# Depthwise-conv kernel with fused group norm: startup DMA order, load-ahead steps, GpSimd halo copy, and a shorter normalisation chain on VectorE

A Trainium2 kernel in raw Bass, reviewed for correctness before it was run.

## The reference

~~~python
import numpy as np
import jax
import jax.numpy as jnp
def _softmax(x, axis=-1):
    return jax.nn.softmax(x, axis=axis)
def _gelu(x):
    return jax.nn.gelu(x, approximate=True)
def _silu(x):
    return jax.nn.silu(x)
def _sigmoid(x):
    return jax.nn.sigmoid(x)
def _layernorm(x, axis=-1, eps=1e-5):
    m = jnp.mean(x, axis=axis, keepdims=True)
    v = jnp.var(x, axis=axis, keepdims=True)
    return (x - m) / jnp.sqrt(v + eps)
def _scatter_add(tgt, idx, src, axis=0):
    return tgt.at[idx].add(src)
def _segment_sum(src, seg, n):
    return jax.ops.segment_sum(src, seg, n)
kernel_name = 'mk_conv_preact_d1_conv_nchw384_6276e6'
def setup_inputs(seed: int = 0):
    np.random.seed(seed)
    _w = jnp.asarray
    def _rec_inputs():
        import jax
        import jax.numpy as jnp
        _gk = jax.random.key(seed)
        x = -0.0001476 + 0.9999 * jax.random.normal(jax.random.fold_in(_gk, 1), (32, 384, 56, 56), jnp.float32)
        return x
    x = _rec_inputs()
    def _L0_conv_setup():
        import jax, jax.numpy as jnp
        import numpy as np
        C = 384
        def dwconv(x, w, pad_h, pad_w, stride=(1, 1)):
            return jax.lax.conv_general_dilated(x, w, window_strides=stride, padding=((pad_h, pad_h), (pad_w, pad_w)), dimension_numbers=('NCHW', 'OIHW', 'NCHW'), feature_group_count=C)
        key = jax.random.key(seed)
        ks = jax.random.split(key, 12)
        f = lambda k, shape: jax.random.normal(k, shape, dtype=jnp.float32) * 0.05
        return {'x': jax.random.normal(ks[0], (32, C, 56, 56), dtype=jnp.float32), 'w77': f(ks[1], (C, 1, 7, 7)), 'b77': f(ks[2], (C,)), 'w53': f(ks[3], (C, 1, 5, 3)), 'b53': f(ks[4], (C,)), 'w35': f(ks[5], (C, 1, 3, 5)), 'b35': f(ks[6], (C,)), 'w7w': f(ks[7], (C, 1, 1, 7)), 'w7h': f(ks[8], (C, 1, 7, 1)), 'w5w': f(ks[9], (C, 1, 1, 5)), 'w5h': f(ks[10], (C, 1, 5, 1))}
    _L0_conv_all = _L0_conv_setup()
    _L0_conv_in = {k: v for k, v in _L0_conv_all.items() if k in ('w77', 'b77', 'w53', 'b53', 'w35', 'b35', 'w7w', 'w7h', 'w5w', 'w5h', )}
    del _L0_conv_all
    return {
        "x": x,
        "L0_conv_w77": _L0_conv_in["w77"],
        "L0_conv_b77": _L0_conv_in["b77"],
        "L0_conv_w53": _L0_conv_in["w53"],
        "L0_conv_b53": _L0_conv_in["b53"],
        "L0_conv_w35": _L0_conv_in["w35"],
        "L0_conv_b35": _L0_conv_in["b35"],
        "L0_conv_w7w": _L0_conv_in["w7w"],
        "L0_conv_w7h": _L0_conv_in["w7h"],
        "L0_conv_w5w": _L0_conv_in["w5w"],
        "L0_conv_w5h": _L0_conv_in["w5h"],
    }
def reference(x, L0_conv_w77, L0_conv_b77, L0_conv_w53, L0_conv_b53, L0_conv_w35, L0_conv_b35, L0_conv_w7w, L0_conv_w7h, L0_conv_w5w, L0_conv_w5h):
    import jax
    import jax.numpy as jnp
    def _L0_conv_ref(x, w77, b77, w53, b53, w35, b35, w7w, w7h, w5w, w5h):
        import jax, jax.numpy as jnp
        import numpy as np
        C = 384
        def dwconv(x, w, pad_h, pad_w, stride=(1, 1)):
            return jax.lax.conv_general_dilated(x, w, window_strides=stride, padding=((pad_h, pad_h), (pad_w, pad_w)), dimension_numbers=('NCHW', 'OIHW', 'NCHW'), feature_group_count=C)
        bias = (b77 + b53 + b35)[None, :, None, None]
        out = dwconv(x, w77, 3, 3) + dwconv(x, w53, 2, 1) + dwconv(x, w35, 1, 2) + dwconv(dwconv(x, w7w, 0, 3), w7h, 3, 0) + dwconv(dwconv(x, w5w, 0, 2), w5h, 2, 0) + bias
        return out
    def _gn(v, G=32, eps=1e-5):
        B_, C_, H_, W_ = v.shape
        g = v.reshape(B_, G, C_ // G, H_, W_)
        m = jnp.mean(g, axis=(2, 3, 4), keepdims=True)
        s = jnp.var(g, axis=(2, 3, 4), keepdims=True)
        return ((g - m) / jnp.sqrt(s + eps)).reshape(v.shape)
    def _ln_c(v, eps=1e-6):
        m = jnp.mean(v, axis=1, keepdims=True)
        s = jnp.var(v, axis=1, keepdims=True)
        return (v - m) / jnp.sqrt(s + eps)
    def _ln_t(v, eps=1e-5):
        m = jnp.mean(v, axis=-1, keepdims=True)
        s = jnp.var(v, axis=-1, keepdims=True)
        return (v - m) / jnp.sqrt(s + eps)
    def _to_tokens(v):
        B_, C_, H_, W_ = v.shape
        return v.reshape(B_, C_, H_ * W_).transpose(0, 2, 1)
    def _from_tokens(t, like):
        B_, C_, H_, W_ = like.shape
        return t.transpose(0, 2, 1).reshape(B_, C_, H_, W_)
    x = x + _L0_conv_ref(_gn(x), L0_conv_w77, L0_conv_b77, L0_conv_w53, L0_conv_b53, L0_conv_w35, L0_conv_b35, L0_conv_w7w, L0_conv_w7h, L0_conv_w5w, L0_conv_w5h)
    return x
_drawn_inputs = setup_inputs
def setup_inputs(seed=0):
    import zlib
    import numpy as np
    out = dict(_drawn_inputs(seed))
    spreads = {}
    factors = {'L0_conv_w7w': 3.654, 'L0_conv_w7h': 3.761, 'L0_conv_w5w': 4.756, 'L0_conv_w5h': 4.898}
    for name, (base, spread) in spreads.items():
        noise = np.random.default_rng([zlib.crc32(name.encode()), seed]).standard_normal(out[name].shape)
        drawn = base * np.exp(spread * noise) if base else spread * noise
        out[name] = jnp.asarray(drawn.astype(out[name].dtype))
    for name, factor in factors.items():
        out[name] = (out[name] * factor).astype(out[name].dtype)
    return out
~~~

## The kernel before

This version passed the check below.

~~~python
import concourse.bass as bass
from concourse import mybir
from contextlib import ExitStack
def kernel_body(nc: bass.Bass, x, w77, b77, w53, b53, w35, b35, w7w, w7h, w5w, w5h, out):
    fp32 = mybir.dt.float32
    fp16 = mybir.dt.float16
    ALU = mybir.AluOpType
    ACT = mybir.ActivationFunctionType
    AX = mybir.AxisListType
    B, C, H, W = x.shape
    P = 128
    GROUPS = 32
    CG = C // GROUPS
    Q = P // B
    ROWS = H // Q
    PIX = ROWS * W
    TW = 8
    NT = W // TW
    HR = ROWS // 2
    GAP = P - HR * TW
    PAD = 3
    TAPS = 2 * PAD + 1
    OW = TW + 2 * PAD
    OR = ROWS + 2 * PAD
    BAND = OR * OW
    HALF = W // 2
    BANK = 512
    SEG = 4 * TW
    HALO_AT = {(False, 0): (0, 0), (False, 1): (0, SEG), (True, 0): (P - SEG, P - SEG), (True, 1): (P - SEG, P - 2 * SEG)}
    CB = C // P
    CHUNK = 4
    NCH = CG // CHUNK
    LOAD_AT = (5, 6, 7, 8)
    XRING = 4
    STAT = 448
    NSTAT = CG * PIX // STAT
    PER_STEP = 2
    EARLY = 7
    N_EARLY = (CG - EARLY) * PER_STEP
    LATE = (NSTAT - N_EARLY) // PER_STEP
    VAR_AT = LATE + 3
    MATS_AT = {8: (1, 0), 0: (0, 1), 4: (0, 2)}
    EPS = 1e-5
    XSCALE = 256.0
    KSCALE = 16384.0
    taps_strip = nc.dram_tensor("taps_strip", [C * 2 * BAND + BAND], fp16, kind="Internal").ap()
    chan_dram = nc.dram_tensor("chan_dram", [2, C], fp32, kind="Internal").ap()
    stats_dram = nc.dram_tensor("stats_dram", [P, 3], fp32, kind="Internal").ap()
    ctx = ExitStack()
    with ctx:
        def sb(name, shape, dt):
            return ctx.enter_context(nc.sbuf_tensor(name, shape, dt))
        def sem(name):
            return ctx.enter_context(nc.semaphore(name))
        xin = sb("xin", [P, XRING, CG, PIX], fp32)
        xnorm = sb("xnorm", [P, 3, NT * P], fp32)
        xT = sb("xT", [P, 2, 2, NT * P], fp16)
        halo = sb("halo", [P, 2, NT * P], fp16)
        band = sb("band", [P, CG, 2, BAND], fp16)
        edge = sb("edge", [P, CG, 2, 2, PAD * OW], fp16)
        y = sb("y", [P, 2, PIX], fp32)
        chan = sb("chan", [P, 2, C], fp32)
        norm = sb("norm", [P, 2, 2], fp32)
        bns = sb("bns", [P, NSTAT, 6], fp32)
        triple = sb("triple", [P, 3], fp32)
        quad = sb("quad", [P, Q, 3], fp32)
        mv = sb("mv", [P, 2], fp32)
        tmp = sb("tmp", [P, 4], fp32)
        root = sb("root", [P, 1], fp32)
        pace = sb("pace", [P, 1], fp32)
        ones = sb("ones", [P, NT], fp16)
        ident = sb("ident", [P, P], fp32)
        k77 = sb("k77", [P, CB, TAPS, TAPS], fp32)
        k53 = sb("k53", [P, CB, 5, 3], fp32)
        k35 = sb("k35", [P, CB, 3, 5], fp32)
        k7w = sb("k7w", [P, CB, 7], fp32)
        k7h = sb("k7h", [P, CB, 7], fp32)
        k5w = sb("k5w", [P, CB, 5], fp32)
        k5h = sb("k5h", [P, CB, 5], fp32)
        tail = sb("tail", [1, BAND], fp16)
        bia = sb("bia", [P, 3, CB], fp32)
        outer7 = sb("outer7", [P, CB, 7, 7], fp32)
        outer5 = sb("outer5", [P, CB, 5, 5], fp32)
        kabs = sb("kabs", [P, CB, TAPS * TAPS], fp32)
        kmax = sb("kmax", [P, CB], fp32)
        krec = sb("krec", [P, CB], fp32)
        chcol = sb("chcol", [P, 2, CB], fp32)
        strip = sb("strip", [P, CB, 2, BAND], fp16)
        tps = ctx.enter_context(nc.psum_tensor("tps", [P, 2, 2 * BANK], fp32))
        cps = ctx.enter_context(nc.psum_tensor("cps", [P, 2, 2, BANK], fp32))
        weights_loaded = sem("weights_loaded")
        strip_zeroed = sem("strip_zeroed")
        ident_zeroed = sem("ident_zeroed")
        ident_ready = sem("ident_ready")
        setup_step = sem("setup_step")
        strip_ready = sem("strip_ready")
        chcol_ready = sem("chcol_ready")
        strip_saved = sem("strip_saved")
        chan_saved = sem("chan_saved")
        chan_loaded = sem("chan_loaded")
        x_loaded = [sem(f"x_loaded{q}") for q in range(Q)]
        x_stored = [sem(f"x_stored{k}") for k in range(NCH)]
        band_loaded = [sem(f"band_loaded{k}") for k in range(NCH)]
        triple_ready = sem("triple_ready")
        triple_saved = sem("triple_saved")
        quad_loaded = sem("quad_loaded")
        stat_step = sem("stat_step")
        var_ready = sem("var_ready")
        root_ready = sem("root_ready")
        norm_ready = sem("norm_ready")
        xnorm_ready = sem("xnorm_ready")
        transposed = sem("transposed")
        lo_ready = sem("lo_ready")
        conv_done = sem("conv_done")
        y_ready = sem("y_ready")
        sum_done = sem("sum_done")
        hi_ready = sem("hi_ready")
        halo_zeroed = sem("halo_zeroed")
        edge_zeroed = sem("edge_zeroed")
        band_zeroed = sem("band_zeroed")
        xnorm_zeroed = sem("xnorm_zeroed")
        halo_above = sem("halo_above")
        halo_rest = sem("halo_rest")
        edge_ready = sem("edge_ready")
        N_STAT_STEPS = 8
        def x_block(dram, g, q, k, chunk):
            return bass.AP(dram.tensor, (g * CG + k) * H * W + q * PIX,
                           [[C * H * W, B], [H * W, chunk], [1, PIX]])
        def x_slot(g, q, k, chunk):
            return xin[q * B:(q + 1) * B, bass.ds(g % XRING, 1), k:k + chunk, :]
        def halo_copy(slot, part, below):
            src_p, dst_p = HALO_AT[below, part]
            dst = halo[dst_p:dst_p + SEG, slot, :].rearrange("p (t c) -> p t c", c=P)
            src = xT[src_p:src_p + SEG, slot, part, :].rearrange("p (t c) -> p t c", c=P)
            return (dst[:, :, 0:P - B], src[:, :, B:P]) if below else (dst[:, :, B:P], src[:, :, 0:P - B])
        block = ctx.enter_context(nc.Block())
        @block.sync
        def _(sp):
            small = [(k77[:, :, :, :], w77, 49), (k53[:, :, :, :], w53, 15), (k35[:, :, :, :], w35, 15),
                     (k7w[:, :, :], w7w, 7), (k7h[:, :, :], w7h, 7), (k5w[:, :, :], w5w, 5), (k5h[:, :, :], w5h, 5),
                     (bia[:, 0, :], b77, 1), (bia[:, 1, :], b53, 1), (bia[:, 2, :], b35, 1)]
            for dst, src, n in small:
                sp.dma_start(dst, bass.AP(src.tensor, 0, [[CB * n, P], [1, CB * n]])).then_inc(weights_loaded, 16)
            sp.wait_ge(strip_ready, 1)
            sp.wait_ge(strip_zeroed, 1)
            sp.dma_start(bass.AP(taps_strip.tensor, 0, [[CB * 2 * BAND, P], [1, CB * 2 * BAND]]),
                         strip[:, :, :, :]).then_inc(strip_saved, 16)
            sp.dma_start(bass.AP(taps_strip.tensor, C * 2 * BAND, [[BAND, 1], [1, BAND]]),
                         tail[:, :]).then_inc(strip_saved, 16)
            def load_band(g, k):
                n = CHUNK * 2 * BAND
                dst = band[:, k * CHUNK:(k + 1) * CHUNK, :, :].rearrange("p c a n -> p (c a n)")
                base = (g * CG + k * CHUNK) * 2 * BAND
                for p0, h0, rows in ((0, 0, HR), (GAP, HR, HR)):
                    sp.dma_start(dst[p0:p0 + rows * TW, :],
                                 bass.AP(taps_strip.tensor, base + h0 * OW,
                                         [[OW, rows], [1, TW], [1, n]])).then_inc(band_loaded[k], 16)
            def share_triples(g):
                sp.wait_ge(triple_ready, g + 1)
                sp.dma_start(bass.AP(stats_dram.tensor, 0, [[3, Q], [3 * Q, B], [1, 3]]),
                             triple[:, :]).then_inc(triple_saved, 16)
            def fetch_quads(g):
                sp.wait_ge(triple_saved, (g + 1) * 16)
                sp.dma_start(quad[:, :, :].rearrange("p q v -> p (q v)"),
                             bass.AP(stats_dram.tensor, 0, [[0, Q], [3 * Q, B], [1, 3 * Q]])).then_inc(quad_loaded, 16)
            def store(g, k):
                sp.wait_ge(sum_done, g * CG + (k + 1) * CHUNK + 2)
                for q in (0, 2, 1, 3):
                    sp.dma_start(x_block(out, g, q, k * CHUNK, CHUNK), x_slot(g, q, k * CHUNK, CHUNK)).then_inc(x_stored[k], 16)
            sp.wait_ge(strip_saved, 32)
            sp.wait_ge(band_zeroed, 1)
            for k in range(NCH):
                load_band(0, k)
            share_triples(0)
            fetch_quads(0)
            def steps(g, first):
                for k in range(NCH):
                    sp.wait_ge(conv_done, g * CG + (k + 1) * CHUNK + 2)
                    sp.wait_ge(band_loaded[k], (g + 1) * 32)
                    load_band(g + 1, k)
                    if not first:
                        sp.wait_ge(x_stored[k], g * (16 * Q))
                    store(g, k)
                    if k == 0:
                        share_triples(g + 1)
                        fetch_quads(g + 1)
            steps(0, True)
            with sp.Fori(1, GROUPS - 1) as g:
                steps(g, False)
            for k in range(NCH):
                sp.wait_ge(x_stored[k], (GROUPS - 1) * (16 * Q))
                store(GROUPS - 1, k)
            for k in range(NCH):
                sp.wait_ge(x_stored[k], GROUPS * (16 * Q))
        @block.gpsimd
        def _(pool):
            nc.gpsimd.memset(ident[:, :], 0.0).then_inc(ident_zeroed, 1)
            nc.gpsimd.memset(tail[:, :], 0.0)
            nc.gpsimd.memset(strip[:, :, :, :], 0.0).then_inc(strip_zeroed, 1)
            pool.wait_ge(ident_zeroed, 1)
            nc.gpsimd.affine_select(out=ident[:, :], in_=ident[:, :], compare_op=ALU.not_equal, fill=1.0,
                                    base=0, pattern=[[-1, P]], channel_multiplier=1).then_inc(ident_ready, 1)
            nc.gpsimd.memset(band[:, :, :, :], 0.0).then_inc(band_zeroed, 1)
            nc.gpsimd.memset(xnorm[:, :, :], 0.0).then_inc(xnorm_zeroed, 1)
            nc.gpsimd.memset(ones[:, :], 1.0)
            nc.gpsimd.memset(halo[:, :, :], 0.0).then_inc(halo_zeroed, 1)
            nc.gpsimd.memset(edge[:, :, :, :, :], 0.0).then_inc(edge_zeroed, 1)
            nc.gpsimd.memset(y[:, 1, 0:1], 0.0).then_inc(conv_done, 2)
            pool.wait_ge(halo_zeroed, 1)
            nc.gpsimd.memset(y[:, 0, 0:1], 0.0).then_inc(sum_done, 2)
            def from_above(n, slot):
                pool.wait_ge(hi_ready, n + 1)
                dst, src = halo_copy(slot, 0, False)
                one = ones[0:SEG, :].unsqueeze(2).to_broadcast([SEG, NT, P - B])
                nc.gpsimd.tensor_tensor(dst, src, one, ALU.mult).then_inc(halo_above, 1)
            def steps(g, last):
                for i in range(CG):
                    n = g * CG + i
                    if i + 1 < CG or not last:
                        from_above(n + 1, (i + 1) % 2)
                    pool.wait_ge(y_ready, n + 3)
                    xs = xin[:, bass.ds(g % XRING, 1), i, :].rearrange("p a n -> p (a n)")
                    nc.gpsimd.tensor_tensor(xs, xs, y[:, i % 2, :], ALU.add).then_inc(sum_done, 1)
            from_above(0, 0)
            with pool.Fori(0, GROUPS - 1) as g:
                steps(g, False)
            steps(GROUPS - 1, True)
        @block.scalar
        def _(act):
            def load(g, q, k, chunk):
                act.dma_start(x_slot(g, q, k, chunk), x_block(x, g, q, k, chunk)).then_inc(x_loaded[q], 16)
            def normalise(g, i, slot):
                xs = xin[:, bass.ds(g % XRING, 1), i, :].rearrange("p a (h t w) -> p (a t) h w", h=ROWS, w=TW)
                nrm = norm[:, bass.ds(g % 2, 1), :].rearrange("p a n -> p (a n)")
                tiles = xnorm[:, slot, ::-1]
                tiles = bass.AP(tiles.tensor, tiles.offset, [tiles.ap[0], [-P, NT], [-GAP, 2], [-1, HR * TW]])
                nc.scalar.activation(tiles, xs, ACT.Identity, bias=nrm[:, 1:2],
                                     scale=nrm[:, 0:1]).then_inc(xnorm_ready, 1)
            def high(slot):
                nc.scalar.activation(xT[:, slot, 0, :], tps[:, slot, 0:NT * P], ACT.Copy).then_inc(hi_ready, 1)
            for k in range(0, CG, CHUNK):
                for q in (0, 2, 1, 3):
                    if k:
                        act.wait_ge(x_loaded[q], 16 * (k // CHUNK))
                    load(0, q, k, CHUNK)
            for q in (0, 2, 1, 3):
                act.wait_ge(x_loaded[q], 16 * NCH)
                load(1, q, 0, CG)
            act.wait_ge(chcol_ready, 1)
            act.dma_start(bass.AP(chan_dram.tensor, 0, [[CB, P], [C, 2], [1, CB]]), chcol[:, :, :]).then_inc(chan_saved, 16)
            def standard_deviation(g):
                act.wait_ge(var_ready, g + 1)
                nc.scalar.activation(root[:, :], tmp[:, 0:1], ACT.Sqrt).then_inc(root_ready, 1)
            act.wait_ge(chan_saved, 16)
            act.dma_start(chan[:, :, :], bass.AP(chan_dram.tensor, 0, [[0, P], [1, 2 * C]])).then_inc(chan_loaded, 16)
            standard_deviation(0)
            act.wait_ge(norm_ready, 1)
            act.wait_ge(xnorm_zeroed, 1)
            act.wait_ge(transposed, 3)
            normalise(0, 0, 0)
            normalise(0, 1, 1)
            act.wait_ge(transposed, 4)
            act.wait_ge(conv_done, 2)
            high(0)
            act.wait_ge(chan_loaded, 16)
            def load_ahead(g, q):
                act.wait_ge(x_loaded[q], (g - 1 + NCH) * 16)
                load(g, q, 0, CG)
            def steps(g, last):
                for i in range(CG):
                    n = g * CG + i
                    if type(g) is int and g == 0:
                        if i < Q:
                            load_ahead(2, i)
                        elif i >= CG - Q:
                            load_ahead(3, i - (CG - Q))
                    elif i in LOAD_AT and not (type(g) is int and g + 3 >= GROUPS):
                        if i == LOAD_AT[0]:
                            for k in range(NCH):
                                act.wait_ge(x_stored[k], g * (16 * Q))
                        load_ahead(g + 3, LOAD_AT.index(i))
                    if i + 1 < CG or not last:
                        act.wait_ge(transposed, n + 5)
                        act.wait_ge(conv_done, n + 2)
                        high((i + 1) % 2)
                    if i + 2 < CG or not last:
                        act.wait_ge(transposed, n + 3)
                        if i + 2 < CG:
                            normalise(g, i + 2, (i + 2) % 3)
                        else:
                            act.wait_ge(norm_ready, g + 2)
                            normalise(g + 1, i + 2 - CG, (i + 2) % 3)
                    act.wait_ge(conv_done, n + 3)
                    act.wait_ge(sum_done, n + 1)
                    nc.scalar.activation(y[:, i % 2, :].rearrange("p (h a w) -> p a h w", h=ROWS, w=HALF),
                                         cps[:, i % 2, :, 0:ROWS * HALF].rearrange("p a (h w) -> p a h w", w=HALF),
                                         ACT.Identity, bias=chan[:, 1, bass.ds(n, 1)],
                                         scale=chan[:, 0, bass.ds(n, 1)]).then_inc(y_ready, 1)
                    if not last and i == VAR_AT:
                        standard_deviation(g + 1)
            steps(0, False)
            with act.Fori(1, GROUPS - 3) as g:
                steps(g, False)
            for g in range(GROUPS - 3, GROUPS):
                steps(g, g == GROUPS - 1)
        @block.vector
        def _(dve):
            done = [0]
            def link(ins):
                done[0] += 1
                ins.then_inc(setup_step, 1)
                dve.wait_ge(setup_step, done[0])
            nc.vector.memset(tmp[:, 0:1], 0.0).then_inc(lo_ready, 2)
            nc.vector.memset(tmp[:, 1:2], 0.0).then_inc(y_ready, 2)
            nc.vector.memset(tmp[:, 2:3], 0.0).then_inc(transposed, 3)
            link(nc.vector.memset(triple[:, 0:1], 1.0))
            dve.wait_ge(weights_loaded, 160)
            nc.vector.tensor_tensor(outer7[:, :, :, :], k7h[:, :, :].unsqueeze(3).to_broadcast([P, CB, 7, 7]),
                                    k7w[:, :, :].unsqueeze(2).to_broadcast([P, CB, 7, 7]), ALU.mult)
            link(nc.vector.tensor_tensor(outer5[:, :, :, :], k5h[:, :, :].unsqueeze(3).to_broadcast([P, CB, 5, 5]),
                                         k5w[:, :, :].unsqueeze(2).to_broadcast([P, CB, 5, 5]), ALU.mult))
            link(nc.vector.tensor_tensor(k77[:, :, 1:6, 2:5], k77[:, :, 1:6, 2:5], k53[:, :, :, :], ALU.add))
            link(nc.vector.tensor_tensor(k77[:, :, 2:5, 1:6], k77[:, :, 2:5, 1:6], k35[:, :, :, :], ALU.add))
            link(nc.vector.tensor_tensor(k77[:, :, :, :], k77[:, :, :, :], outer7[:, :, :, :], ALU.add))
            link(nc.vector.tensor_tensor(k77[:, :, 1:6, 1:6], k77[:, :, 1:6, 1:6], outer5[:, :, :, :], ALU.add))
            flat = k77[:, :, :, :].rearrange("p c a b -> p c (a b)")
            link(nc.vector.scalar_tensor_tensor(out=kabs[:, :, :], in0=flat, scalar=-1.0, in1=flat, op0=ALU.mult, op1=ALU.max))
            link(nc.vector.tensor_reduce(kmax[:, :], kabs[:, :, :], AX.X, ALU.max))
            link(nc.vector.tensor_scalar(kmax[:, :], kmax[:, :], 1e-30, None, ALU.max))
            link(nc.vector.reciprocal(krec[:, :], kmax[:, :]))
            link(nc.vector.tensor_scalar(krec[:, :], krec[:, :], KSCALE, None, ALU.mult))
            link(nc.vector.tensor_tensor(kabs[:, :, :], flat, krec[:, :].unsqueeze(2).to_broadcast([P, CB, 49]), ALU.mult))
            dve.wait_ge(strip_zeroed, 1)
            hi, lo = [strip[:, :, part, :].rearrange("p c (a b) -> p c a b", b=OW)[:, :, OR - TAPS:, OW - TAPS:]
                      for part in range(2)]
            scaled = kabs[:, :, :].rearrange("p c (a b) -> p c a b", b=TAPS)
            link(nc.vector.tensor_copy(hi, scaled))
            nc.vector.tensor_tensor(lo, scaled, hi, ALU.subtract).then_inc(strip_ready, 1)
            nc.vector.tensor_scalar(chcol[:, 0, :], kmax[:, :], 1.0 / (KSCALE * XSCALE), None, ALU.mult)
            link(nc.vector.tensor_tensor(bia[:, 0, :], bia[:, 0, :], bia[:, 1, :], ALU.add))
            nc.vector.tensor_tensor(chcol[:, 1, :], bia[:, 0, :], bia[:, 2, :], ALU.add).then_inc(chcol_ready, 1)
            def statistics(g, s):
                if type(g) is int and g == 0:
                    if s * STAT % (CHUNK * PIX) == 0:
                        for q in range(Q):
                            dve.wait_ge(x_loaded[q], 16 * (s * STAT // (CHUNK * PIX) + 1))
                elif s == 0:
                    for q in range(Q):
                        dve.wait_ge(x_loaded[q], (g + NCH) * 16)
                xg = xin[:, bass.ds(g % XRING, 1), :, :].rearrange("p a c n -> p (a c n)")
                return nc.vector.bn_stats(bns[:, s, :], xg[:, s * STAT:(s + 1) * STAT])
            def aggregate(g):
                dve.wait_ge(stat_step, N_STAT_STEPS * g + 1)
                nc.vector.memset(pace[:, :], 0.0)
                nc.vector.bn_aggr(triple[:, 1:3], bns[:, :, :].rearrange("p s v -> p (s v)")).then_inc(triple_ready, 1)
            ve, r0, u = tmp[:, 0:1], tmp[:, 1:2], tmp[:, 2:3]
            def variance(g):
                dve.wait_ge(quad_loaded, (g + 1) * 16)
                nc.vector.memset(pace[:, :], 0.0)
                nc.vector.bn_aggr(mv[:, :], quad[:, :, :].rearrange("p q v -> p (q v)")).then_inc(stat_step, 1)
                dve.wait_ge(stat_step, N_STAT_STEPS * g + 2)
                nc.vector.tensor_scalar(ve, mv[:, 1:2], EPS, None, ALU.add).then_inc(var_ready, 1)
            def finish_norm(g):
                step = N_STAT_STEPS * g + 2
                nrm = norm[:, bass.ds(g % 2, 1), :].rearrange("p a n -> p (a n)")
                dve.wait_ge(root_ready, g + 1)
                nc.vector.reciprocal(r0, root[:, :]).then_inc(stat_step, 1)
                dve.wait_ge(stat_step, step + 1)
                nc.vector.tensor_tensor(u, r0, r0, ALU.mult).then_inc(stat_step, 1)
                dve.wait_ge(stat_step, step + 2)
                nc.vector.tensor_tensor(u, u, ve, ALU.mult).then_inc(stat_step, 1)
                dve.wait_ge(stat_step, step + 3)
                nc.vector.tensor_scalar(u, u, -0.5 * XSCALE, 1.5 * XSCALE, ALU.mult, ALU.add).then_inc(stat_step, 1)
                dve.wait_ge(stat_step, step + 4)
                nc.vector.tensor_tensor(nrm[:, 0:1], r0, u, ALU.mult).then_inc(stat_step, 1)
                dve.wait_ge(stat_step, step + 5)
                nc.vector.tensor_tensor(u, mv[:, 0:1], nrm[:, 0:1], ALU.mult).then_inc(stat_step, 1)
                dve.wait_ge(stat_step, step + 6)
                nc.vector.tensor_scalar(nrm[:, 1:2], u, -1.0, None, ALU.mult).then_inc(norm_ready, 1)
            def low(n, slot):
                dve.wait_ge(hi_ready, n + 1)
                nc.vector.tensor_tensor(xT[:, slot, 1, :], tps[:, slot, 0:NT * P], xT[:, slot, 0, :],
                                        ALU.subtract).then_inc(lo_ready, 1)
            def halo_parts(n, slot):
                dst, src = halo_copy(slot, 0, True)
                nc.vector.tensor_copy(dst, src)
                dve.wait_ge(lo_ready, n + 3)
                dst, src = halo_copy(slot, 1, False)
                nc.vector.tensor_copy(dst, src)
                dst, src = halo_copy(slot, 1, True)
                nc.vector.tensor_copy(dst, src).then_inc(halo_rest, 1)
            def edge_matrices(g, k):
                dve.wait_ge(band_loaded[k], (g + 1) * 32)
                if not (type(g) is int and g == 0):
                    dve.wait_ge(conv_done, (g - 1) * CG + (k + 1) * CHUNK + 2)
                ch = slice(k * CHUNK, (k + 1) * CHUNK)
                top = (PAD + ROWS) * OW
                for below, m0 in ((False, top), (True, 0)):
                    src_p, lo_p = HALO_AT[below, 1]
                    m = band[src_p:src_p + SEG, ch, :, m0:m0 + PAD * OW]
                    nc.vector.tensor_copy(edge[src_p:src_p + SEG, ch, :, int(below), :], m)
                    ins = nc.vector.tensor_copy(edge[lo_p:lo_p + SEG, ch, 0, int(below), :], m[:, :, 0, :])
                ins.then_inc(edge_ready, 1)
            for s in range(NSTAT):
                last = statistics(0, s)
            last.then_inc(stat_step, 1)
            aggregate(0)
            variance(0)
            finish_norm(0)
            dve.wait_ge(edge_zeroed, 1)
            edge_matrices(0, 0)
            low(0, 0)
            dve.wait_ge(halo_zeroed, 1)
            halo_parts(0, 0)
            def steps(g):
                first = type(g) is int and g == 0
                more = [not (type(g) is int and g + ahead >= GROUPS) for ahead in range(3)]
                for i in range(CG):
                    if i == VAR_AT + 1 and more[1]:
                        finish_norm(g + 1)
                    if i + 1 < CG or more[1]:
                        low(g * CG + i + 1, (i + 1) % 2)
                        halo_parts(g * CG + i + 1, (i + 1) % 2)
                    if i in MATS_AT and more[MATS_AT[i][0]]:
                        edge_matrices(g + MATS_AT[i][0], MATS_AT[i][1])
                    if i == VAR_AT and more[1]:
                        variance(g + 1)
                    if i <= LATE and more[1]:
                        n = NSTAT // LATE if first else PER_STEP
                        start = i * n + (0 if first else N_EARLY)
                        for s in range(start, min(start + n, NSTAT)):
                            last = statistics(g + 1, s)
                        if i == LATE:
                            last.then_inc(stat_step, 1)
                            dve.wait_ge(triple_saved, (g + 1) * 16)
                            aggregate(g + 1)
                    if i >= EARLY and more[2]:
                        if i == EARLY:
                            dve.wait_ge(triple_ready, g + 2)
                        for s in range((i - EARLY) * PER_STEP, (i - EARLY + 1) * PER_STEP):
                            statistics(g + 2, s)
            steps(0)
            with dve.Fori(1, GROUPS - 2) as g:
                steps(g)
            steps(GROUPS - 2)
            steps(GROUPS - 1)
        @block.tensor
        def _(pe):
            def transpose(n, xslot, slot):
                pe.wait_ge(xnorm_ready, n + 1)
                pe.wait_ge(lo_ready, n + 1)
                for t in range(NT):
                    last = nc.tensor.transpose(tps[:, slot, t * P:(t + 1) * P],
                                               xnorm[:, xslot, t * P:(t + 1) * P], ident[:, :])
                last.then_inc(transposed, 1)
            spans = []
            for t in range(NT):
                reach = W - (t + 1) * TW - PAD
                for half in range(2):
                    lo, hi = max(reach, half * HALF), min(reach + OW, (half + 1) * HALF)
                    if lo < hi:
                        spans.append((t, half, lo - half * HALF, hi - lo, lo - reach))
            def convolve(n, i):
                slot = i % 2
                pe.wait_ge(hi_ready, n + 1)
                pe.wait_ge(y_ready, n + 1)
                started = set()
                for xpart, kpart in ((0, 0), (0, 1), (1, 0)):
                    if xpart == 1:
                        pe.wait_ge(lo_ready, n + 3)
                    mat = band[:, i, kpart, :].rearrange("p (h w) -> p h w", w=OW)[:, PAD:PAD + ROWS, :]
                    for t, half, col, cols, off in spans:
                        dst = cps[:, slot, half, 0:ROWS * HALF].rearrange("p (h w) -> p h w", w=HALF)
                        nc.tensor.matmul(dst[:, :, col:col + cols], xT[:, slot, xpart, t * P:(t + 1) * P],
                                         mat[:, :, off:off + cols], start=half not in started, stop=False,
                                         skip_group_check=True)
                        started.add(half)
                pe.wait_ge(halo_above, n + 1)
                pe.wait_ge(halo_rest, n + 1)
                for kpart in range(2):
                    mat = edge[:, i, kpart, :, :].rearrange("p e (h w) -> p e h w", w=OW)
                    for j, (t, half, col, cols, off) in enumerate(spans):
                        dst = cps[:, slot, half, col:col + cols]
                        dst = bass.AP(dst.tensor, dst.offset,
                                      [dst.ap[0], [(ROWS - PAD) * HALF, 2], [HALF, PAD], [1, cols]])
                        stop = kpart == 1 and not any(s[1] == half for s in spans[j + 1:])
                        last = nc.tensor.matmul(dst, halo[:, slot, t * P:(t + 1) * P], mat[:, :, :, off:off + cols],
                                                start=False, stop=stop, skip_group_check=True)
                last.then_inc(conv_done, 1)
            pe.wait_ge(ident_ready, 1)
            pe.wait_ge(transposed, 3)
            transpose(0, 0, 0)
            def steps(g, last_group):
                for i in range(CG):
                    n = g * CG + i
                    if i + 1 < CG or not last_group:
                        transpose(n + 1, (i + 1) % 3, (i + 1) % 2)
                    if i % CHUNK == 0:
                        pe.wait_ge(band_loaded[i // CHUNK], (g + 1) * 32)
                        pe.wait_ge(edge_ready, g * NCH + i // CHUNK + 1)
                    convolve(n, i)
            with pe.Fori(0, GROUPS - 1) as g:
                steps(g, False)
            steps(GROUPS - 1, True)
_INS = ['x', 'L0_conv_w77', 'L0_conv_b77', 'L0_conv_w53', 'L0_conv_b53', 'L0_conv_w35', 'L0_conv_b35',
        'L0_conv_w7w', 'L0_conv_w7h', 'L0_conv_w5w', 'L0_conv_w5h']
def kernel(**inputs):
    import numpy as _np
    import concourse.bacc as _bacc
    from concourse import mybir as _mybir
    from concourse.bass_utils import run_bass_kernel_spmd as _run
    nc = _bacc.Bacc("TRN2", target_bir_lowering=False, num_devices=1)
    arrays, args = {}, []
    for name in _INS:
        a = _np.asarray(inputs[name])
        if a.ndim == 4 and name != 'x':
            a = a[:, :, ::-1, ::-1]
        a = _np.ascontiguousarray(a)
        arrays[f"in_{name}_dram"] = a
        args.append(nc.dram_tensor(f"in_{name}_dram", a.shape, _mybir.dt.from_np(a.dtype), kind="ExternalInput").ap())
    shape = arrays["in_x_dram"].shape
    args.append(nc.dram_tensor("out_0_dram", shape, _mybir.dt.float32, kind="ExternalOutput").ap())
    kernel_body(nc, *args)
    r = _run(nc, [arrays], core_ids=[0])
    return r.results[0]["out_0_dram"]
~~~

## The change

The change shortens the kernel's startup and its per-group critical path. Seven of group 0's statistics run before the weight setup, the first statistics exchange goes ahead of two tap-band loads, and most of group 1's input load is held back until that exchange has finished. Two fused `scalar_tensor_tensor` instructions cut the normalisation chain from eight counted steps to six, and that chain now runs after the next channel's residual and halo work. The GpSimd halo move becomes a plain copy behind a small pacing instruction, and steady-state input loads are issued in the last four channel steps of a group.

~~~diff
--- before.py
+++ after.py
@@ -29,9 +29,9 @@
     HALO_AT = {(False, 0): (0, 0), (False, 1): (0, SEG), (True, 0): (P - SEG, P - SEG), (True, 1): (P - SEG, P - 2 * SEG)}
     CB = C // P
     CHUNK = 4
     NCH = CG // CHUNK
-    LOAD_AT = (5, 6, 7, 8)
+    LOAD_AT = (8, 9, 10, 11)
     XRING = 4
     STAT = 448
     NSTAT = CG * PIX // STAT
     PER_STEP = 2
@@ -67,9 +67,10 @@
         mv = sb("mv", [P, 2], fp32)
         tmp = sb("tmp", [P, 4], fp32)
         root = sb("root", [P, 1], fp32)
         pace = sb("pace", [P, 1], fp32)
-        ones = sb("ones", [P, NT], fp16)
+        pool_zero = sb("pool_zero", [P, 1], fp32)
+        pool_pace = sb("pool_pace", [P, 2], fp32)
         ident = sb("ident", [P, P], fp32)
         k77 = sb("k77", [P, CB, TAPS, TAPS], fp32)
         k53 = sb("k53", [P, CB, 5, 3], fp32)
         k35 = sb("k35", [P, CB, 3, 5], fp32)
@@ -120,10 +121,11 @@
         band_zeroed = sem("band_zeroed")
         xnorm_zeroed = sem("xnorm_zeroed")
         halo_above = sem("halo_above")
         halo_rest = sem("halo_rest")
+        pool_zeroed = sem("pool_zeroed")
         edge_ready = sem("edge_ready")
-        N_STAT_STEPS = 8
+        N_STAT_STEPS = 6
         def x_block(dram, g, q, k, chunk):
             return bass.AP(dram.tensor, (g * CG + k) * H * W + q * PIX,
                            [[C * H * W, B], [H * W, chunk], [1, PIX]])
         def x_slot(g, q, k, chunk):
@@ -168,12 +170,13 @@
                 for q in (0, 2, 1, 3):
                     sp.dma_start(x_block(out, g, q, k * CHUNK, CHUNK), x_slot(g, q, k * CHUNK, CHUNK)).then_inc(x_stored[k], 16)
             sp.wait_ge(strip_saved, 32)
             sp.wait_ge(band_zeroed, 1)
-            for k in range(NCH):
-                load_band(0, k)
+            load_band(0, 0)
             share_triples(0)
             fetch_quads(0)
+            for k in range(1, NCH):
+                load_band(0, k)
             def steps(g, first):
                 for k in range(NCH):
                     sp.wait_ge(conv_done, g * CG + (k + 1) * CHUNK + 2)
                     sp.wait_ge(band_loaded[k], (g + 1) * 32)
@@ -201,19 +204,20 @@
             nc.gpsimd.affine_select(out=ident[:, :], in_=ident[:, :], compare_op=ALU.not_equal, fill=1.0,
                                     base=0, pattern=[[-1, P]], channel_multiplier=1).then_inc(ident_ready, 1)
             nc.gpsimd.memset(band[:, :, :, :], 0.0).then_inc(band_zeroed, 1)
             nc.gpsimd.memset(xnorm[:, :, :], 0.0).then_inc(xnorm_zeroed, 1)
-            nc.gpsimd.memset(ones[:, :], 1.0)
+            nc.gpsimd.memset(pool_zero[:, :], 0.0).then_inc(pool_zeroed, 1)
             nc.gpsimd.memset(halo[:, :, :], 0.0).then_inc(halo_zeroed, 1)
             nc.gpsimd.memset(edge[:, :, :, :, :], 0.0).then_inc(edge_zeroed, 1)
             nc.gpsimd.memset(y[:, 1, 0:1], 0.0).then_inc(conv_done, 2)
             pool.wait_ge(halo_zeroed, 1)
+            pool.wait_ge(pool_zeroed, 1)
             nc.gpsimd.memset(y[:, 0, 0:1], 0.0).then_inc(sum_done, 2)
             def from_above(n, slot):
                 pool.wait_ge(hi_ready, n + 1)
+                nc.gpsimd.tensor_tensor(pool_pace[:, slot:slot + 1], pool_zero[:, :], pool_zero[:, :], ALU.add)
                 dst, src = halo_copy(slot, 0, False)
-                one = ones[0:SEG, :].unsqueeze(2).to_broadcast([SEG, NT, P - B])
-                nc.gpsimd.tensor_tensor(dst, src, one, ALU.mult).then_inc(halo_above, 1)
+                nc.gpsimd.tensor_copy(dst, src).then_inc(halo_above, 1)
             def steps(g, last):
                 for i in range(CG):
                     n = g * CG + i
                     if i + 1 < CG or not last:
@@ -242,18 +246,21 @@
                 for q in (0, 2, 1, 3):
                     if k:
                         act.wait_ge(x_loaded[q], 16 * (k // CHUNK))
                     load(0, q, k, CHUNK)
-            for q in (0, 2, 1, 3):
-                act.wait_ge(x_loaded[q], 16 * NCH)
-                load(1, q, 0, CG)
+            act.wait_ge(x_loaded[0], 16 * NCH)
+            load(1, 0, 0, CG)
             act.wait_ge(chcol_ready, 1)
             act.dma_start(bass.AP(chan_dram.tensor, 0, [[CB, P], [C, 2], [1, CB]]), chcol[:, :, :]).then_inc(chan_saved, 16)
             def standard_deviation(g):
                 act.wait_ge(var_ready, g + 1)
                 nc.scalar.activation(root[:, :], tmp[:, 0:1], ACT.Sqrt).then_inc(root_ready, 1)
             act.wait_ge(chan_saved, 16)
             act.dma_start(chan[:, :, :], bass.AP(chan_dram.tensor, 0, [[0, P], [1, 2 * C]])).then_inc(chan_loaded, 16)
+            act.wait_ge(quad_loaded, 16)
+            for q in range(1, Q):
+                act.wait_ge(x_loaded[q], 16 * NCH)
+                load(1, q, 0, CG)
             standard_deviation(0)
             act.wait_ge(norm_ready, 1)
             act.wait_ge(xnorm_zeroed, 1)
             act.wait_ge(transposed, 3)
@@ -313,8 +320,21 @@
             nc.vector.memset(tmp[:, 0:1], 0.0).then_inc(lo_ready, 2)
             nc.vector.memset(tmp[:, 1:2], 0.0).then_inc(y_ready, 2)
             nc.vector.memset(tmp[:, 2:3], 0.0).then_inc(transposed, 3)
             link(nc.vector.memset(triple[:, 0:1], 1.0))
+            def statistics(g, s):
+                if type(g) is int and g == 0:
+                    if s * STAT % (CHUNK * PIX) == 0:
+                        for q in range(Q):
+                            dve.wait_ge(x_loaded[q], 16 * (s * STAT // (CHUNK * PIX) + 1))
+                elif s == 0:
+                    for q in range(Q):
+                        dve.wait_ge(x_loaded[q], (g + NCH) * 16)
+                xg = xin[:, bass.ds(g % XRING, 1), :, :].rearrange("p a c n -> p (a c n)")
+                return nc.vector.bn_stats(bns[:, s, :], xg[:, s * STAT:(s + 1) * STAT])
+            FIRST = CHUNK * PIX // STAT
+            for s in range(FIRST):
+                statistics(0, s)
             dve.wait_ge(weights_loaded, 160)
             nc.vector.tensor_tensor(outer7[:, :, :, :], k7h[:, :, :].unsqueeze(3).to_broadcast([P, CB, 7, 7]),
                                     k7w[:, :, :].unsqueeze(2).to_broadcast([P, CB, 7, 7]), ALU.mult)
             link(nc.vector.tensor_tensor(outer5[:, :, :, :], k5h[:, :, :].unsqueeze(3).to_broadcast([P, CB, 5, 5]),
@@ -338,18 +358,8 @@
             nc.vector.tensor_tensor(lo, scaled, hi, ALU.subtract).then_inc(strip_ready, 1)
             nc.vector.tensor_scalar(chcol[:, 0, :], kmax[:, :], 1.0 / (KSCALE * XSCALE), None, ALU.mult)
             link(nc.vector.tensor_tensor(bia[:, 0, :], bia[:, 0, :], bia[:, 1, :], ALU.add))
             nc.vector.tensor_tensor(chcol[:, 1, :], bia[:, 0, :], bia[:, 2, :], ALU.add).then_inc(chcol_ready, 1)
-            def statistics(g, s):
-                if type(g) is int and g == 0:
-                    if s * STAT % (CHUNK * PIX) == 0:
-                        for q in range(Q):
-                            dve.wait_ge(x_loaded[q], 16 * (s * STAT // (CHUNK * PIX) + 1))
-                elif s == 0:
-                    for q in range(Q):
-                        dve.wait_ge(x_loaded[q], (g + NCH) * 16)
-                xg = xin[:, bass.ds(g % XRING, 1), :, :].rearrange("p a c n -> p (a c n)")
-                return nc.vector.bn_stats(bns[:, s, :], xg[:, s * STAT:(s + 1) * STAT])
             def aggregate(g):
                 dve.wait_ge(stat_step, N_STAT_STEPS * g + 1)
                 nc.vector.memset(pace[:, :], 0.0)
                 nc.vector.bn_aggr(triple[:, 1:3], bns[:, :, :].rearrange("p s v -> p (s v)")).then_inc(triple_ready, 1)
@@ -365,31 +375,28 @@
                 nrm = norm[:, bass.ds(g % 2, 1), :].rearrange("p a n -> p (a n)")
                 dve.wait_ge(root_ready, g + 1)
                 nc.vector.reciprocal(r0, root[:, :]).then_inc(stat_step, 1)
                 dve.wait_ge(stat_step, step + 1)
-                nc.vector.tensor_tensor(u, r0, r0, ALU.mult).then_inc(stat_step, 1)
+                nc.vector.scalar_tensor_tensor(out=u, in0=r0, scalar=ve, in1=r0, op0=ALU.mult, op1=ALU.mult).then_inc(stat_step, 1)
                 dve.wait_ge(stat_step, step + 2)
-                nc.vector.tensor_tensor(u, u, ve, ALU.mult).then_inc(stat_step, 1)
+                nc.vector.tensor_scalar(u, u, -0.5 * XSCALE, 1.5 * XSCALE, ALU.mult, ALU.add).then_inc(stat_step, 1)
                 dve.wait_ge(stat_step, step + 3)
-                nc.vector.tensor_scalar(u, u, -0.5 * XSCALE, 1.5 * XSCALE, ALU.mult, ALU.add).then_inc(stat_step, 1)
+                nc.vector.tensor_tensor(nrm[:, 0:1], r0, u, ALU.mult).then_inc(stat_step, 1)
                 dve.wait_ge(stat_step, step + 4)
-                nc.vector.tensor_tensor(nrm[:, 0:1], r0, u, ALU.mult).then_inc(stat_step, 1)
-                dve.wait_ge(stat_step, step + 5)
-                nc.vector.tensor_tensor(u, mv[:, 0:1], nrm[:, 0:1], ALU.mult).then_inc(stat_step, 1)
-                dve.wait_ge(stat_step, step + 6)
-                nc.vector.tensor_scalar(nrm[:, 1:2], u, -1.0, None, ALU.mult).then_inc(norm_ready, 1)
+                nc.vector.scalar_tensor_tensor(out=nrm[:, 1:2], in0=mv[:, 0:1], scalar=-1.0, in1=nrm[:, 0:1],
+                                               op0=ALU.mult, op1=ALU.mult).then_inc(norm_ready, 1)
             def low(n, slot):
                 dve.wait_ge(hi_ready, n + 1)
                 nc.vector.tensor_tensor(xT[:, slot, 1, :], tps[:, slot, 0:NT * P], xT[:, slot, 0, :],
                                         ALU.subtract).then_inc(lo_ready, 1)
             def halo_parts(n, slot):
                 dst, src = halo_copy(slot, 0, True)
                 nc.vector.tensor_copy(dst, src)
                 dve.wait_ge(lo_ready, n + 3)
-                dst, src = halo_copy(slot, 1, False)
-                nc.vector.tensor_copy(dst, src)
-                dst, src = halo_copy(slot, 1, True)
-                nc.vector.tensor_copy(dst, src).then_inc(halo_rest, 1)
+                for below in (False, True):
+                    dst, src = halo_copy(slot, 1, below)
+                    ins = nc.vector.tensor_copy(dst, src)
+                ins.then_inc(halo_rest, 1)
             def edge_matrices(g, k):
                 dve.wait_ge(band_loaded[k], (g + 1) * 32)
                 if not (type(g) is int and g == 0):
                     dve.wait_ge(conv_done, (g - 1) * CG + (k + 1) * CHUNK + 2)
@@ -400,9 +407,9 @@
                     m = band[src_p:src_p + SEG, ch, :, m0:m0 + PAD * OW]
                     nc.vector.tensor_copy(edge[src_p:src_p + SEG, ch, :, int(below), :], m)
                     ins = nc.vector.tensor_copy(edge[lo_p:lo_p + SEG, ch, 0, int(below), :], m[:, :, 0, :])
                 ins.then_inc(edge_ready, 1)
-            for s in range(NSTAT):
+            for s in range(FIRST, NSTAT):
                 last = statistics(0, s)
             last.then_inc(stat_step, 1)
             aggregate(0)
             variance(0)
@@ -415,20 +422,20 @@
             def steps(g):
                 first = type(g) is int and g == 0
                 more = [not (type(g) is int and g + ahead >= GROUPS) for ahead in range(3)]
                 for i in range(CG):
-                    if i == VAR_AT + 1 and more[1]:
-                        finish_norm(g + 1)
                     if i + 1 < CG or more[1]:
                         low(g * CG + i + 1, (i + 1) % 2)
                         halo_parts(g * CG + i + 1, (i + 1) % 2)
+                    if i == VAR_AT + 1 and more[1]:
+                        finish_norm(g + 1)
                     if i in MATS_AT and more[MATS_AT[i][0]]:
                         edge_matrices(g + MATS_AT[i][0], MATS_AT[i][1])
                     if i == VAR_AT and more[1]:
                         variance(g + 1)
-                    if i <= LATE and more[1]:
-                        n = NSTAT // LATE if first else PER_STEP
-                        start = i * n + (0 if first else N_EARLY)
+                    if first <= i <= LATE and more[1]:
+                        n = NSTAT // (LATE - 1) if first else PER_STEP
+                        start = (i - 1) * n if first else i * n + N_EARLY
                         for s in range(start, min(start + n, NSTAT)):
                             last = statistics(g + 1, s)
                         if i == LATE:
                             last.then_inc(stat_step, 1)
~~~

## The check

The check is the build for the chip, then a run in the instruction-level simulator with its race detector on. The run must end, and the outputs must be finite and agree with the reference within bounds. The ways it can end:

A. it passes
B. a data race: two accesses to the same memory (SBUF, PSUM or DRAM) that nothing orders, a PSUM bank conflict among them
C. a semaphore race: a wait that different increments can meet, or an increment or clear that is not ordered with a wait and can change what the wait sees
D. deadlock or hang: instructions wait on each other for ever, whether the build finds the cycle, the simulator stops, or the run times out
E. NaN or inf turns up in an output or on the way
F. wrong values: finite, but they differ from the reference by more than the check allows
G. a read of memory that was never written or still holds another tile's data, or an access out of bounds
H. the build refuses the kernel: no space, an operand or instruction that the hardware rules do not allow, or a check of the builder such as low-precision accumulation
I. the chip stops the program with an error

## The review, before the run

**Statistics semaphore.** `N_STAT_STEPS` goes from 8 to 6. Increments of `stat_step` per group are: last `bn_stats` 1, `bn_aggr` into `mv` 1, reciprocal 1, `r0*ve*r0` 1, `tensor_scalar` 1, and `nrm[:, 0:1]` 1. That makes 6; the last instruction raises `norm_ready`. The waits run 6g+1, 6g+2, then `step + 1` to `step + 4`, which is 6g+6. Group g+1 begins at 6(g+1)+1, so the counts agree.

**Fused arithmetic.** (r0·ve)·r0 is the old r0²·ve, and (mv·−1)·nrm0 is the old bias. The scalar `ve` is written under `var_ready`. VectorE reads it only after `root_ready`, which ScalarE raises after waiting on `var_ready`. `r0`, `u` and `nrm[:, 0:1]` each have a wait between write and read. All operands start at partition 0.

**Moved `finish_norm`.** At i=9 it now follows `low` and `halo_parts`. Those need `high` from ScalarE's step 9, which comes after `standard_deviation(g + 1)` at the end of ScalarE's step 8. That in turn needs `variance(g + 1)`, issued in VectorE's step 8. ScalarE first waits for `norm_ready` g+2 at i=10, after issuing that step's `high`. There is no cycle.

**Group coverage.** `FIRST` is 4·784/448 = 7, exactly chunk 0, and s=0 waits for 16 on each `x_loaded[q]`. The rest starts at s=7, where the wait for 32 falls. For group 1, `first <= i <= LATE` gives i=1..5 with n = 21//4 = 5: starts 0, 5, 10, 15, 20, and the last is cut to one. All 21 are covered and `last` is set at i=5. Other groups keep 10 early and 11 late.

**Startup order.** ScalarE waits on `quad_loaded` before `load(1, q)` for q=1..3. That wait needs all of group 0's loads, already issued, plus VectorE's setup and SP's strip save and exchange. None needs group 1. VectorE wants group 1 only at i=1 of `steps(0)`. SP issues `load_band(0, 1)` after the exchange, and its first reader is `edge_matrices(0, 1)` at i=0 of `steps(0)`. `fetch_quads(1)` needs convolutions that follow ScalarE's wait, so the wait for 16 is unambiguous.

**`LOAD_AT`.** Loading g+3 into slot (g−1)%4 at i=8..11 still follows the waits for `x_stored[k]` at g·64. SP waits for that same value before `store(g, k)`, so later stores cannot fill the count. `load_ahead` needs group g+2's load, issued one group earlier. Its first statistics run at i=7 of group g+1, so nothing waits on a load still to be issued behind it.

**GpSimd copy.** This deserves the least trust, because `pool_pace` is written without an increment of its own. The next write of the same column is two channels later. Between them run the copy's `halo_above`, the convolution's `conv_done`, `high`, and GpSimd's wait on `hi_ready`. CG is even, so slot parity holds across groups. The old code already relied on a later GpSimd increment covering an earlier instruction (`tail` before `strip_zeroed`). `pool_zero` is read only after `pool_zeroed`. The copy has the old source, destination, fp16 type and `hi_ready` wait. `high` waits for convolution n−2, which protects the halo slot.

**Other buffers.** `norm[(g+1)%2]` was last read in group g−1, before `standard_deviation(g + 1)`, so the rewrite is ordered. `mv` and `bns` are reused behind the exchange chain. The `halo_parts` loop keeps its order, so the last copy still raises `halo_rest`. PSUM use is untouched.

**Space.** SBUF use is about 207 KB per partition. The Trainium skill's SBUF page gives roughly 208 KiB (213 KB) usable, and the small tensors hardly change the total.

Chances: A 90%, B 3%, C 1%, D 2%, E 0.5%, F 1%, G 0.5%, H 1.5%, I 0.5%.

Forecast: A

## The result

The version passed the check.

## An earlier try

An earlier version of this change failed with a data race:

~~~text
RaceCondition: Single-core race (core 0)
WRITE(pool_pace) without proper synchronization with prior op WRITE(pool_pace) which is Pool instruction #17, but this WRITE is only synchronized with Pool instructions through #15.
Prior Instruction I-376 :  PL TensorTensor wait:S[hi_ready]>=1 out=[dt.float32@pool_pace_set:[[1, 128], [1, 1]]] in=[dt.float32@pool_zero_set:[[1, 128], [1, 1]], dt.float32@pool_zero_set:[[1, 128], [1, 1]]] op=AluOpType.add 
Current Instruction I-388 :  PL TensorTensor wait:S[hi_ready]>=R[Pool_tmp_385] out=[dt.float32@pool_pace_set:[[1, 128], [1, 1]]] in=[dt.float32@pool_zero_set:[[1, 128], [1, 1]], dt.float32@pool_zero_set:[[1, 128], [1, 1]]] op=AluOpType.add 
~~~

From that version to this one:

~~~diff
--- before.py
+++ after.py
@@ -69,7 +69,7 @@
         root = sb("root", [P, 1], fp32)
         pace = sb("pace", [P, 1], fp32)
         pool_zero = sb("pool_zero", [P, 1], fp32)
-        pool_pace = sb("pool_pace", [P, 1], fp32)
+        pool_pace = sb("pool_pace", [P, 2], fp32)
         ident = sb("ident", [P, P], fp32)
         k77 = sb("k77", [P, CB, TAPS, TAPS], fp32)
         k53 = sb("k53", [P, CB, 5, 3], fp32)
@@ -214,7 +214,7 @@
             nc.gpsimd.memset(y[:, 0, 0:1], 0.0).then_inc(sum_done, 2)
             def from_above(n, slot):
                 pool.wait_ge(hi_ready, n + 1)
-                nc.gpsimd.tensor_tensor(pool_pace[:, :], pool_zero[:, :], pool_zero[:, :], ALU.add)
+                nc.gpsimd.tensor_tensor(pool_pace[:, slot:slot + 1], pool_zero[:, :], pool_zero[:, :], ALU.add)
                 dst, src = halo_copy(slot, 0, False)
                 nc.gpsimd.tensor_copy(dst, src).then_inc(halo_above, 1)
             def steps(g, last):
~~~

## Which parts matter

Each of these was run through the same check:

- the change without its part at lines 369 to 404 (from `nc.vector.tensor_tensor(u, r0, r0, ALU.mult).then_inc(stat_step, 1)`) of the kernel before: failed with a data race ("RaceCondition: Single-core race (core 0) / READ(bns) without proper synchronization with prior op WRITE(bns) which is DVE instruction #122, but this READ is only synchronized with DVE instructions through #118. / Prior Instruction I-1679 : DVE BNStats out=[dt.float32@bns_set+120:[[126, 128], [1, 6]]] in=[dt.float32@xin_set+18368:[[37632, 128], [1, 448]]]  update:S[stat_step]++1")

## Why

**The pacing column.** `from_above` writes `pool_pace` with no increment of its own. An increment on a later GpSimd instruction must therefore cover that write before the same column is written again.

The earlier try had one column and raced. Its prior write waits `hi_ready>=1`, which is `from_above(0, 0)`. The next call is `from_above(1, 1)` at the top of the loop, with nothing else of GpSimd's in between. It waits for `hi_ready` 2, raised by `high` in ScalarE's step n=0. That step waits `act.wait_ge(conv_done, n + 2)`, which is 2, and GpSimd's start-up increment `memset(y[:, 1, 0:1], 0.0).then_inc(conv_done, 2)` already gives 2. No edge led back to channel 0's pacing write. The tool agrees: write #17, ordered only through #15.

With `pool_pace[:, slot:slot + 1]` the column returns two channels later. `from_above(2, 0)` waits for `hi_ready` 3. That `high` belongs to step n=1 and waits for `conv_done` 3, so for convolution 0. Convolution 0 waits `pe.wait_ge(halo_above, n + 1)`, raised by channel 0's copy, which follows the pacing write in GpSimd's order. The offset is the same for every n, and CG = 12 is even, so the slots keep alternating across groups. A distance of one is too short and two is enough. The passing run confirms that the detector accepts the chain.

**The statistics count.** The new chain raises `stat_step` six times per group: the last `bn_stats`, `bn_aggr` into `mv`, and four steps of `finish_norm`. `N_STAT_STEPS = 6` matches.

The run without lines 369 to 404 kept 6 but restored the old chain, which raises it eight times. Group 0 then leaves the count at 8, while `aggregate(1)` waits for 6·1+1 = 7. That wait is already met. The reported write fits: `bns` offset 120 is s = 20, and `xin` offset 18368 is 9408 + 20·448, so it is group 1's last `bn_stats`. The read of `bns` was ordered only through #118, and the write was #122. The same part also held the `halo_parts` loop and `range(FIRST, NSTAT)`, but repeating seven statistics does not explain this unordered read; the count does.

**Group 1's statistics.** `first <= i <= LATE` leaves trips 1 to 5, and 21 // (LATE - 1) gives 5 each, with starts 0, 5, 10, 15 and 20. Keeping the old 4 per trip would stop at 20 of 21 and leave group 0's last entry in `bns` (not run).

**The moved `finish_norm`.** In trip i = 9 it follows `low`, which needs `high` from ScalarE's step 9. ScalarE issues `standard_deviation(g + 1)` at the end of step 8 and waits `norm_ready` at step 10, so nothing waits in a circle. At i = 11 it would have hung. There VectorE's `low` stands before `finish_norm` and needs `high` of ScalarE's step 11, while ScalarE stands earlier, in step 10, waiting for `norm_ready` (not run).

**Late loads.** `LOAD_AT` at 8 to 11 keeps the waits `x_stored[k]` ≥ g·64 before slot (g−1)%4 is overwritten. The first statistics on that load come at i = 7 of the next group.

**Start-up.** `act.wait_ge(quad_loaded, 16)` depends on group 0's loads, VectorE's setup and SP's exchange. None of these waits for group 1.

**Not settled.** No run isolates the late loads, the start-up order, the move of `finish_norm` or the plain copy. No run removes `pool_pace`, so whether it is needed is not shown.

## On a chip

The pass says nothing of speed on a chip: nothing shown measures whether the new load order or the pacing instruction helps. The Trainium skill's GPSIMD page warns that consecutive Pool instructions do not order the eight cores against each other; by the code, the halo copy reads `xT`, which ScalarE wrote and `hi_ready` guards, so that hazard does not appear here.

## The review in hindsight

The forecast was right. The deciding steps were the count "That makes 6" against waits up to 6g+6, and the `pool_pace` chain: "The next write of the same column is two channels later." The runs bear on exactly these two places: a chain of eight against a constant of 6 raced on `bns`, and a single pacing column raced on `pool_pace`.

One gap is real. The review listed "the copy's `halo_above`, the convolution's `conv_done`, `high`, and GpSimd's wait on `hi_ready`" but did not put numbers on them for `pool_pace`; its one number, "`high` waits for convolution n−2", came later in the paragraph and was used for the halo slot. The wait `conv_done` ≥ n+2, with a starting credit of 2, shows by reading that `high` for channel n+1 vouches only for convolution n−1. That makes two columns the fewest that work, and the review did not say so. The phrase "`mv` and `bns` are reused behind the exchange chain" was also short, though it holds.

## What to carry to other kernels

When a scratch write on GpSimd, VectorE or ScalarE carries no increment and no drain of its engine stands between it and its next write, follow the waits back from that next write to an increment carried by a later engine instruction (not a sequencer-only one) on the same engine, and subtract the starting credits of each semaphore: this shows how many channels apart the reuse must at least be, and so how many columns are needed at the least. When a chain of counted steps is shortened, recount its increments per trip against the stride constant in the waits; a stride that is too small lets a later trip's wait be met by an earlier trip's leftovers, and in the run here the fault showed as a data race on `bns`, the buffer that the wait was guarding.
